# Linear attention block with conditional scale, shift and gated residual

A Trainium2 kernel in raw Bass, and a series of changes to it. Each change is traced through the code, then its result is given.

The kernel is written with explicit semaphores, one instruction stream per engine, and software-pipelines the B batch items: for item i the tensor engine projects keys, values and queries and forms the context while it finishes queries and outputs of items i - 1 and i - 2. The scalar engine normalises, exponentiates and copies out of PSUM, the vector engine does statistics, maxima, masks and most low halves of the split operands, and Pool computes reciprocal square roots, the context bias and the residual. Most buffers exist once, so most reuse is ordered by a counting semaphore whose threshold is computed from the item index. After the item loops, `silu`, `split_s`, `project_out`, `gate_o` and `add_residual` run per item, and the sync engine stores each item when `res_done` reaches it.

## The inputs

The reference program's inputs, by name, type and shape:

~~~text
x: float32 [8, 256, 256]
cond_1024: float32 [8, 256]
L0_cond_norm_g: float32 [256]
L0_cond_norm_b: float32 [256]
L0_cond_Wq: float32 [256, 256]
L0_cond_bq: float32 [256]
L0_cond_Wk: float32 [256, 256]
L0_cond_bk: float32 [256]
L0_cond_Wv: float32 [256, 256]
L0_cond_bv: float32 [256]
L0_cond_emb_W: float32 [256, 512]
L0_cond_emb_b: float32 [512]
L0_cond_sn_g: float32 [256]
L0_cond_sn_b: float32 [256]
L0_cond_out_W: float32 [256, 256]
L0_cond_out_b: float32 [256]
~~~

## The kernel

This version passes the check below.

~~~python
from contextlib import ExitStack
import numpy as np
import concourse.bass as bass
from concourse import mybir
F32 = mybir.dt.float32
F32R = mybir.dt.float32r
ALU = mybir.AluOpType
ACT = mybir.ActivationFunctionType
AX = mybir.AxisListType
P = 128
HEADS = 16
EPS = 1e-5
def linear_attention_block(nc, x, cond, wq, wk, wv, emb_w, out_w, out_b, vectors, bqv, out):
    B, N, D = x.shape
    T, C = N // P, D // P
    DH = D // HEADS
    HC = P // DH
    W = DH + 1
    assert T == 2 and C == 2 and B % 2 == 0 and B >= 8
    ctx = ExitStack()
    with ctx:
        def sb(name, shape, dt=F32):
            return ctx.enter_context(nc.sbuf_tensor(name, shape, dt))
        def psum(name, shape):
            return ctx.enter_context(nc.psum_tensor(name, shape, F32))
        def sem(name):
            return ctx.enter_context(nc.semaphore(name))
        w_raw = {n: sb(f"w{n}_raw", [P, C, D]) for n in "qkvo"}
        w_hi = {n: sb(f"w{n}_hi", [P, C, D], F32R) for n in "qkvo"}
        w_lo = {n: sb(f"w{n}_lo", [P, C, D], F32R) for n in "qkvo"}
        emb_sb = sb("emb_sb", [P, C, 2 * D])
        NV = 2 * B + 14
        vec = sb("vec", [P, NV])
        at = 2 * B
        cond_v = vec[:, 0:at].rearrange("p (b c) -> p c b", c=C)
        g_v, b_v, bk_v, sng_v, snb_v = (vec[:, at + 2 * k:at + 2 * k + 2] for k in range(5))
        embb_v = vec[:, at + 10:at + 14]
        bqv_row = sb("bqv_row", [1, 2, D])
        outb_bc = sb("outb_bc", [P, D])
        gate_bc = sb("gate_bc", [P, B, D])
        ident = sb("ident", [P, P])
        ones = sb("ones", [P, P])
        head_mask = sb("head_mask", [P, HC, W])
        minus_half = sb("minus_half", [P, 2])
        bias_sel = sb("bias_sel", [P, P], F32R)
        bias_row0 = sb("bias_row0", [P, P])
        bq_rows = sb("bq_rows", [P, D], F32R)
        bq_hi = sb("bq_hi", [P, D], F32R)
        ck_sb = sb("ck_sb", [P, C])
        cv_blk = sb("cv_blk", [P, C, HC, DH])
        silu_e = sb("silu_e", [P, C, B])
        silu_1e = sb("silu_1e", [P, C, B])
        silu_r = sb("silu_r", [P, C, B])
        silu_c = sb("silu_c", [P, C, B])
        emb_o = sb("emb_o", [P, 2 * C, B])
        scale1 = sb("scale1", [P, C, B])
        shift_t = sb("shift_t", [P, C, B])
        h_scale = sb("h_scale", [P, B, C])
        h_bias = sb("h_bias", [P, B, C])
        x_all = sb("x_all", [P, B, T, D])
        h_all = sb("h_all", [P, B, C, N])
        st1 = sb("st1", [P, T, 6])
        mv1 = sb("mv1", [P, T, 2])
        ve1 = sb("ve1", [P, T])
        rstd1 = sb("rstd1", [P, T])
        nmr1 = sb("nmr1", [P, T])
        xhat = sb("xhat", [P, T, D])
        xt_hi = sb("xt_hi", [P, 2, C, N], F32R)
        xt_lo = sb("xt_lo", [P, 2, C, N], F32R)
        kmax0 = sb("kmax0", [P, C])
        kmax = sb("kmax", [P, C])
        kbias = sb("kbias", [P, C])
        ksum = sb("ksum", [P, C])
        krec = sb("krec", [P, C])
        ek = sb("ek", [P, C, N])
        ek_tok = sb("ek_tok", [P, T, D])
        qmax = sb("qmax", [P, T, HEADS])
        q_sh = sb("q_sh", [P, T, D])
        eq = sb("eq", [P, C, N])
        v_tok = sb("v_tok", [P, T, D])
        ctx_m = sb("ctx_m", [P, C, HC, DH])
        ctx_bd = sb("ctx_bd", [P, C, HC, W])
        qrec = sb("qrec", [P, T, HEADS])
        y = sb("y", [P, T, D])
        st2 = sb("st2", [P, T, 6])
        mv2 = sb("mv2", [P, T, 2])
        ve2 = sb("ve2", [P, T])
        rstd2 = sb("rstd2", [P, T])
        yhat = sb("yhat", [P, T, D])
        gob = sb("gob", [P, D])
        s_f = sb("s_f", [P, B, C, N])
        s_hi = sb("s_hi", [P, B, C, N], F32R)
        s_lo = sb("s_lo", [P, B, C, N], F32R)
        o_g = sb("o_g", [P, 2, T, D])
        ps_x = psum("ps_x", [P, C, N])
        ps_k = psum("ps_k", [P, C, N])
        ps_q = psum("ps_q", [P, T, D])
        ps_v = psum("ps_v", [P, T, D])
        ps_t = psum("ps_t", [P, T, D])
        ps_cb = psum("ps_cb", [P, 512])
        ps_c = ps_cb[:, 0:C * P].rearrange("p (c n) -> p c n", c=C)
        ps_y = psum("ps_y", [P, 2, 512])
        ps_o = (ps_q, ps_v)
        x_in = [sem("x0_in"), sem("x1_in"), sem("x_rest_in")]
        w_in = {n: sem(f"w{n}_in") for n in "qkvo"}
        vec_in, row_in, gate_in, emb_in = sem("vec_in"), sem("row_in"), sem("gate_in"), sem("emb_in")
        row0_done = sem("row0_done")
        ident_done, mask_done, const_done = sem("ident_done"), sem("mask_done"), sem("const_done")
        w_hi_done, w_lo_done = sem("w_hi_done"), sem("w_lo_done")
        ck_mm_done, cqv_mm_done, emb_mm_done = sem("ck_mm_done"), sem("cqv_mm_done"), sem("emb_mm_done")
        ck_done, bq_rows_done = sem("ck_done"), sem("bq_rows_done")
        cv_done, silu_e_done, silu_c_done = sem("cv_done"), sem("silu_e_done"), sem("silu_c_done")
        small_done, affine_done = sem("small_done"), sem("affine_done")
        xt_mm, k_mm, q_mm, v_mm = sem("xt_mm"), sem("k_mm"), sem("q_mm"), sem("v_mm")
        ekt_mm, qt_mm, ctx_mm, y_mm, yt_mm = (sem(n) for n in ("ekt_mm", "qt_mm", "ctx_mm", "y_mm", "yt_mm"))
        st1_done, mv1_done = sem("st1_done"), sem("mv1_done")
        ve1_done, rstd1_done, xhat_done = sem("ve1_done"), sem("rstd1_done"), sem("xhat_done")
        nmr1_done = sem("nmr1_done")
        xt_hi_done, xt_lo_done = sem("xt_hi_done"), sem("xt_lo_done")
        kmax0_done, kmax_done, kbias_done = sem("kmax0_done"), sem("kmax_done"), sem("kbias_done")
        ek_done, ek_tok_done, krec_done = sem("ek_done"), sem("ek_tok_done"), sem("krec_done")
        qmax_done, q_sh_done, eq_done = sem("qmax_done"), sem("q_sh_done"), sem("eq_done")
        v_done, ctx_m_done, ctx_bd_done = sem("v_done"), sem("ctx_m_done"), sem("ctx_bd_done")
        qrec_done, y_done = sem("qrec_done"), sem("y_done")
        st2_done, mv2_done = sem("st2_done"), sem("mv2_done")
        ve2_done, rstd2_done, yhat_done = sem("ve2_done"), sem("rstd2_done"), sem("yhat_done")
        h_done, gob_done, xres_done = sem("h_done"), sem("gob_done"), sem("xres_done")
        s_f_done, s_hi_done, s_lo_done = sem("s_f_done"), sem("s_hi_done"), sem("s_lo_done")
        o_mm, o_g_done, res_done, stored = sem("o_mm"), sem("o_g_done"), sem("res_done"), sem("stored")
        x_dram = x.rearrange("b (p t) d -> p b t d", t=T)
        out_dram = out.rearrange("b (p t) d -> p b t d", t=T)
        block = ctx.enter_context(nc.Block())
        @block.sync
        def _(sp):
            sp.dma_start(x_all[:, 0, :, :], x_dram[:, 0, :, :]).then_inc(x_in[0], 16)
            sp.dma_start(w_raw["k"][:, :, :], wk.rearrange("(c p) n -> p c n", p=P)).then_inc(w_in["k"], 16)
            sp.dma_start(x_all[:, 1, :, :], x_dram[:, 1, :, :]).then_inc(x_in[1], 16)
            for n, w in (("v", wv), ("q", wq)):
                sp.dma_start(w_raw[n][:, :, :], w.rearrange("(c p) n -> p c n", p=P)).then_inc(w_in[n], 16)
            sp.dma_start(emb_sb[:, :, :], emb_w.rearrange("(c p) n -> p c n", p=P)).then_inc(emb_in, 16)
            sp.dma_start(x_all[:, 2:B, :, :], x_dram[:, 2:B, :, :]).then_inc(x_in[2], 16)
            sp.dma_start(w_raw["o"][:, :, :], out_w.rearrange("(c p) n -> p c n", p=P)).then_inc(w_in["o"], 16)
            sp.dma_start(gate_bc[:, :, :].rearrange("p b d -> p (b d)"),
                         cond.rearrange("b d -> (b d)").partition_broadcast(P)).then_inc(gate_in, 16)
            sp.dma_start(outb_bc[:, :], out_b.partition_broadcast(P)).then_inc(gate_in, 16)
            with sp.Fori(0, B) as b:
                sp.wait_ge(res_done, b + 1)
                sp.dma_start(out_dram[:, b, :, :], x_all[:, b, :, :]).then_inc(stored, 16)
            sp.wait_ge(stored, 16 * B)
        @block.tensor
        def _(pe):
            mm = nc.tensor.matmul
            def three_passes(dst, lhs_hi, lhs_lo, rhs_hi, rhs_lo, last=True):
                passes = [(l, r, c) for c in range(C)
                          for l, r in ((lhs_hi, rhs_hi), (lhs_hi, rhs_lo), (lhs_lo, rhs_hi))]
                for n, (l, r, c) in enumerate(passes):
                    ins = mm(dst, l(c), r(c), start=(n == 0), stop=(last and n == len(passes) - 1))
                return ins
            def keep_busy(n):
                for _ in range(n):
                    mm(ps_k[:, 0, 0:P], ones[:, :], ones[:, :], start=True, stop=True)
            def transpose_x(i):
                pe.wait_ge(xhat_done, i + 1)
                if not isinstance(i, int) or i >= 2:
                    pe.wait_ge(eq_done, i - 1)
                for c in range(C):
                    for t in range(T):
                        ins = nc.tensor.transpose(ps_x[:, c, t * P:(t + 1) * P],
                                                  xhat[:, t, c * P:(c + 1) * P], ident[:, :])
                ins.then_inc(xt_mm, 1)
            def project_k(i, par):
                pe.wait_ge(xt_hi_done, i + 1)
                pe.wait_ge(xt_lo_done, i + 1)
                for h in range(C):
                    cols = slice(h * P, (h + 1) * P)
                    ins = three_passes(ps_k[:, h, :],
                                       lambda c: w_hi["k"][:, c, cols], lambda c: w_lo["k"][:, c, cols],
                                       lambda c: xt_hi[:, par, c, :], lambda c: xt_lo[:, par, c, :])
                ins.then_inc(k_mm, 1)
            def project_v(i, par):
                for t in range(T):
                    toks = slice(t * P, (t + 1) * P)
                    ins = three_passes(ps_v[:, t, :],
                                       lambda c: xt_hi[:, par, c, toks], lambda c: xt_lo[:, par, c, toks],
                                       lambda c: w_hi["v"][:, c, :], lambda c: w_lo["v"][:, c, :])
                ins.then_inc(v_mm, 1)
            def project_q(i, par):
                for t in range(T):
                    toks = slice(t * P, (t + 1) * P)
                    three_passes(ps_q[:, t, :],
                                 lambda c: xt_hi[:, par, c, toks], lambda c: xt_lo[:, par, c, toks],
                                 lambda c: w_hi["q"][:, c, :], lambda c: w_lo["q"][:, c, :], last=False)
                    if isinstance(i, int) and i == 0 and t == 0:
                        pe.wait_ge(bq_rows_done, 3)
                    ins = mm(ps_q[:, t, :], bias_sel[:, :], bq_rows[:, :], start=False, stop=True)
                ins.then_inc(q_mm, 1)
            def transpose_ek(i):
                pe.wait_ge(ek_done, 2 * (i + 1))
                if not isinstance(i, int) or i >= 2:
                    pe.wait_ge(h_done, i - 1)
                for t in range(T):
                    for h in range(C):
                        ins = nc.tensor.transpose(ps_t[:, t, h * P:(h + 1) * P],
                                                  ek[:, h, t * P:(t + 1) * P], ident[:, :])
                ins.then_inc(ekt_mm, 1)
            def transpose_q(i):
                pe.wait_ge(q_sh_done, i + 1)
                for h in range(C):
                    for t in range(T):
                        ins = nc.tensor.transpose(ps_x[:, h, t * P:(t + 1) * P],
                                                  q_sh[:, t, h * P:(h + 1) * P], ident[:, :])
                ins.then_inc(qt_mm, 1)
            def context(i):
                pe.wait_ge(v_done, i + 1)
                pe.wait_ge(ek_tok_done, i + 1)
                if not isinstance(i, int) or i >= 1:
                    pe.wait_ge(ctx_m_done, 2 * i)
                for h in range(C):
                    cols = slice(h * P, (h + 1) * P)
                    for t in range(T):
                        ins = mm(ps_c[:, h, :], ek_tok[:, t, cols], v_tok[:, t, cols],
                                 start=(t == 0), stop=(t == T - 1))
                ins.then_inc(ctx_mm, 1)
            def attend(i):
                pe.wait_ge(eq_done, i + 1)
                pe.wait_ge(ctx_bd_done, i + 1)
                for t in range(T):
                    for h in range(C):
                        ins = mm(ps_y[:, t, h * HC * W:(h + 1) * HC * W], eq[:, h, t * P:(t + 1) * P],
                                 ctx_bd[:, h, :, :], start=True, stop=True)
                ins.then_inc(y_mm, 1)
            def transpose_y(i):
                pe.wait_ge(yhat_done, 2 * (i + 1))
                for h in range(C):
                    for t in range(T):
                        ins = nc.tensor.transpose(ps_t[:, h, t * P:(t + 1) * P],
                                                  yhat[:, t, h * P:(h + 1) * P], ident[:, :])
                ins.then_inc(yt_mm, 1)
            def step(i, par, last=False):
                project_k(i, par)
                transpose_q(i - 1)
                project_v(i, par)
                transpose_y(i - 2)
                if not last:
                    transpose_x(i + 1)
                attend(i - 1)
                transpose_ek(i)
                project_q(i, par)
                context(i)
            def project_out(b):
                pe.wait_ge(s_hi_done, b + 1)
                pe.wait_ge(s_lo_done, b + 1)
                if b >= 2:
                    pe.wait_ge(o_g_done, b - 1)
                for t in range(T):
                    toks = slice(t * P, (t + 1) * P)
                    ins = three_passes(ps_o[b % 2][:, t, :],
                                       lambda c: s_hi[:, b, c, toks], lambda c: s_lo[:, b, c, toks],
                                       lambda c: w_hi["o"][:, c, :], lambda c: w_lo["o"][:, c, :])
                ins.then_inc(o_mm, 1)
            pe.wait_ge(const_done, 2)
            keep_busy(12)
            pe.wait_ge(ident_done, 2)
            transpose_x(0)
            pe.wait_ge(vec_in, 16)
            pe.wait_ge(w_in["k"], 16)
            for h in range(C):
                for c in range(C):
                    ins = mm(ps_c[:, 1, h:h + 1], w_raw["k"][:, c, h * P:(h + 1) * P], b_v[:, c:c + 1],
                             start=(c == 0), stop=(c == C - 1))
            ins.then_inc(ck_mm_done, 1)
            pe.wait_ge(w_hi_done, 2)
            pe.wait_ge(w_lo_done, 2)
            project_k(0, 0)
            pe.wait_ge(w_hi_done, 4)
            pe.wait_ge(w_lo_done, 4)
            project_v(0, 0)
            transpose_x(1)
            pe.wait_ge(row_in, 16)
            pe.wait_ge(const_done, 2)
            for k, n in enumerate("qv"):
                pe.wait_ge(w_in[n], 16)
                for c in range(C):
                    mm(ps_y[:, 0, k * D:(k + 1) * D], b_v[:, c:c + 1].to_broadcast([P, P]),
                       w_raw[n][:, c, :], start=(c == 0), stop=False)
                mm(ps_y[:, 0, k * D:(k + 1) * D], ones[0:1, :], bqv_row[:, k, :],
                   start=False, stop=True).then_inc(cqv_mm_done, 1)
            transpose_ek(0)
            pe.wait_ge(w_hi_done, 6)
            pe.wait_ge(w_lo_done, 6)
            project_q(0, 0)
            pe.wait_ge(ck_done, 1)
            context(0)
            pe.wait_ge(silu_c_done, 1)
            pe.wait_ge(emb_in, 16)
            for j in range(2 * C):
                for c in range(C):
                    ins = mm(ps_y[:, 1, j * B:(j + 1) * B], emb_sb[:, c, j * P:(j + 1) * P],
                             silu_c[:, c, :], start=(c == 0), stop=(c == C - 1))
            ins.then_inc(emb_mm_done, 1)
            project_k(1, 1)
            transpose_q(0)
            project_v(1, 1)
            transpose_x(2)
            pe.wait_ge(affine_done, 2)
            attend(0)
            transpose_ek(1)
            project_q(1, 1)
            context(1)
            with pe.Fori(2, B - 3, 2) as i:
                step(i, 0)
                step(i + 1, 1)
            step(B - 2, 0)
            step(B - 1, 1, last=True)
            keep_busy(2)
            transpose_q(B - 1)
            keep_busy(3)
            attend(B - 1)
            keep_busy(4)
            pe.wait_ge(w_lo_done, 7)
            for b in range(B):
                project_out(b)
                if b == 0:
                    transpose_y(B - 2)
                if b == 2:
                    pe.wait_ge(h_done, B - 1)
                    transpose_y(B - 1)
        @block.vector
        def _(dve):
            def stats_x(i, t):
                dve.bn_stats(st1[:, t, :], x_all[:, i, t, :]).then_inc(st1_done, 1)
            def aggregate_x(i):
                dve.drain()
                for t in range(T):
                    dve.bn_aggr(mv1[:, t, :], st1[:, t, :]).then_inc(mv1_done, 1)
            def variance_x(i):
                dve.wait_ge(mv1_done, 2 * (i + 1))
                dve.tensor_scalar(ve1[:, :], mv1[:, :, 1], EPS, None, ALU.add).then_inc(ve1_done, 1)
            def mean_x(i):
                dve.wait_ge(rstd1_done, i + 1)
                if not isinstance(i, int) or i >= 1:
                    dve.wait_ge(xhat_done, i)
                dve.scalar_tensor_tensor(out=nmr1[:, :], in0=mv1[:, :, 0], scalar=-1.0, in1=rstd1[:, :],
                                         op0=ALU.mult, op1=ALU.mult).then_inc(nmr1_done, 1)
            def split_x(i, par):
                dve.wait_ge(xt_hi_done, i + 1)
                dve.tensor_tensor(xt_lo[:, par, :, :], ps_x[:, :, :], xt_hi[:, par, :, :].bitcast(F32),
                                  ALU.subtract).then_inc(xt_lo_done, 1)
            def k_max0(i):
                dve.wait_ge(k_mm, i + 1)
                dve.tensor_reduce(kmax0[:, :], ps_k[:, :, :], AX.X, ALU.max).then_inc(kmax0_done, 1)
            def k_max(i):
                dve.wait_ge(kmax0_done, i + 1)
                dve.tensor_tensor(kmax[:, :], kmax0[:, :], ck_sb[:, :], ALU.add).then_inc(kmax_done, 1)
            def k_bias(i):
                dve.wait_ge(kmax_done, i + 1)
                dve.tensor_tensor(kbias[:, :], ck_sb[:, :], kmax[:, :], ALU.subtract).then_inc(kbias_done, 1)
            def k_reciprocal(i):
                dve.wait_ge(ek_done, 2 * (i + 1))
                dve.reciprocal(krec[:, :], ksum[:, :]).then_inc(krec_done, 1)
            def q_max(i):
                dve.wait_ge(q_mm, i + 1)
                dve.tensor_reduce(qmax[:, :, :], ps_q[:, :, :].rearrange("p t (h d) -> p t h d", d=DH),
                                  AX.X, ALU.max).then_inc(qmax_done, 1)
            def q_shift(i):
                dve.wait_ge(qmax_done, i + 1)
                dve.tensor_tensor(q_sh[:, :, :].rearrange("p t (h d) -> p (t h) d", d=DH),
                                  ps_q[:, :, :].rearrange("p t (h d) -> p (t h) d", d=DH),
                                  qmax[:, :, :].rearrange("p t h -> p (t h)").unsqueeze(2)
                                  .to_broadcast([P, T * HEADS, DH]),
                                  ALU.subtract).then_inc(q_sh_done, 1)
            def mask_context(i):
                dve.wait_ge(ctx_mm, i + 1)
                dve.wait_ge(krec_done, i + 1)
                for h in range(C):
                    dve.scalar_tensor_tensor(out=ctx_m[:, h, :, :],
                                             in0=ps_c[:, h, :].rearrange("p (j d) -> p j d", d=DH),
                                             scalar=krec[:, h:h + 1], in1=head_mask[:, :, 0:DH],
                                             op0=ALU.mult, op1=ALU.mult).then_inc(ctx_m_done, 1)
            def scale_y(i):
                dve.wait_ge(y_mm, i + 1)
                heads = ps_y[:, :, 0:HEADS * W].rearrange("p t (h w) -> p t h w", w=W)
                dve.reciprocal(qrec[:, :, :], heads[:, :, :, DH]).then_inc(qrec_done, 1)
                dve.wait_ge(qrec_done, i + 1)
                dve.tensor_tensor(y[:, :, :].rearrange("p t (h d) -> p t h d", d=DH), heads[:, :, :, 0:DH],
                                  qrec[:, :, :].unsqueeze(3).to_broadcast([P, T, HEADS, DH]),
                                  ALU.mult).then_inc(y_done, 1)
            def stats_y(i):
                dve.wait_ge(y_done, i + 1)
                for t in range(T):
                    dve.bn_stats(st2[:, t, :], y[:, t, :]).then_inc(st2_done, 1)
            def aggregate_y(i):
                dve.drain()
                for t in range(T):
                    dve.bn_aggr(mv2[:, t, :], st2[:, t, :]).then_inc(mv2_done, 1)
            def variance_y(i):
                dve.wait_ge(mv2_done, 2 * (i + 1))
                dve.tensor_scalar(ve2[:, :], mv2[:, :, 1], EPS, None, ALU.add).then_inc(ve2_done, 1)
            def normalise_y(i, t):
                dve.wait_ge(rstd2_done, i + 1)
                dve.tensor_scalar(yhat[:, t, :], y[:, t, :], mv2[:, t, 0:1], rstd2[:, t:t + 1],
                                  ALU.subtract, ALU.mult).then_inc(yhat_done, 1)
            def step(i, par, last=False, stats=True):
                if not last:
                    mean_x(i + 1)
                q_max(i - 1)
                aggregate_y(i - 2)
                q_shift(i - 1)
                variance_y(i - 2)
                mask_context(i - 1)
                k_max0(i)
                normalise_y(i - 2, 0)
                k_max(i)
                normalise_y(i - 2, 1)
                k_bias(i)
                if stats:
                    stats_x(i + 2, 0)
                    stats_x(i + 2, 1)
                    aggregate_x(i + 2)
                    variance_x(i + 2)
                scale_y(i - 1)
                if not last:
                    split_x(i + 1, 1 - par)
                k_reciprocal(i)
                stats_y(i - 1)
            def split_s(b):
                dve.wait_ge(s_f_done, b + 1)
                dve.wait_ge(s_hi_done, b + 1)
                dve.tensor_tensor(s_lo[:, b, :, :], s_f[:, b, :, :], s_hi[:, b, :, :].bitcast(F32),
                                  ALU.subtract).then_inc(s_lo_done, 1)
            def gate_o(b):
                dve.wait_ge(o_mm, b + 1)
                if b >= 2:
                    dve.wait_ge(res_done, b - 1)
                dve.tensor_tensor(o_g[:, b % 2, :, :], ps_o[b % 2][:, :, :],
                                  gate_bc[:, b, :].unsqueeze(1).to_broadcast([P, T, D]),
                                  ALU.mult).then_inc(o_g_done, 1)
            def weight_lo(n, k):
                for c in range(C):
                    dve.wait_ge(w_hi_done, 2 * k + c + 1)
                    dve.scalar_tensor_tensor(out=w_lo[n][:, c, :], in0=w_raw[n][:, c, :], scalar=g_v[:, c:c + 1],
                                             in1=w_hi[n][:, c, :].bitcast(F32), op0=ALU.mult,
                                             op1=ALU.subtract).then_inc(w_lo_done, 1)
            def all_stats(i):
                dve.wait_ge(x_in[min(i, 2)], 16)
                for t in range(T):
                    stats_x(i, t)
                aggregate_x(i)
                variance_x(i)
            all_stats(0)
            mean_x(0)
            dve.wait_ge(vec_in, 16)
            weight_lo("k", 0)
            dve.wait_ge(silu_e_done, 1)
            dve.tensor_scalar(silu_1e[:, :, :], silu_e[:, :, :], 1.0, None, ALU.add).then_inc(small_done, 1)
            dve.wait_ge(small_done, 1)
            dve.reciprocal(silu_r[:, :, :], silu_1e[:, :, :]).then_inc(small_done, 1)
            all_stats(1)
            split_x(0, 0)
            dve.wait_ge(small_done, 2)
            dve.tensor_tensor(silu_c[:, :, :], silu_r[:, :, :], cond_v, ALU.mult).then_inc(silu_c_done, 1)
            mean_x(1)
            weight_lo("v", 1)
            dve.wait_ge(ck_mm_done, 1)
            dve.tensor_tensor(ck_sb[:, :], ps_c[:, 1, 0:C], bk_v, ALU.add).then_inc(ck_done, 1)
            dve.wait_ge(ck_done, 1)
            k_max0(0)
            k_max(0)
            k_bias(0)
            weight_lo("q", 2)
            split_x(1, 1)
            dve.wait_ge(cqv_mm_done, 2)
            dve.tensor_copy(bq_rows[0:64, :], ps_y[0:64, 0, 0:D]).then_inc(bq_rows_done, 1)
            dve.tensor_copy(bq_hi[64:P, :], ps_y[64:P, 0, 0:D]).then_inc(small_done, 1)
            dve.wait_ge(small_done, 3)
            dve.tensor_tensor(bq_rows[64:P, :], ps_y[64:P, 0, 0:D], bq_hi[64:P, :].bitcast(F32),
                              ALU.subtract).then_inc(bq_rows_done, 1)
            k_reciprocal(0)
            all_stats(2)
            dve.wait_ge(mask_done, 3)
            for h in range(C):
                ins = dve.tensor_tensor(cv_blk[:, h, :, :],
                                        ps_y[:, 0, D + h * P:D + (h + 1) * P].rearrange("p (j d) -> p j d", d=DH),
                                        head_mask[:, :, 0:DH], ALU.mult)
            ins.then_inc(cv_done, 1)
            q_max(0)
            mean_x(2)
            q_shift(0)
            mask_context(0)
            k_max0(1)
            dve.wait_ge(emb_mm_done, 1)
            dve.tensor_tensor(emb_o[:, :, :], ps_y[:, 1, 0:2 * C * B].rearrange("p (j b) -> p j b", b=B),
                              embb_v.unsqueeze(2).to_broadcast([P, 2 * C, B]), ALU.add).then_inc(small_done, 1)
            k_max(1)
            dve.wait_ge(small_done, 4)
            dve.tensor_scalar(scale1[:, :, :], emb_o[:, 0:C, :], 1.0, None, ALU.add).then_inc(small_done, 1)
            k_bias(1)
            dve.wait_ge(small_done, 5)
            dve.tensor_tensor(h_scale[:, :, :].rearrange("p b c -> p c b"), scale1[:, :, :],
                              sng_v.unsqueeze(2).to_broadcast([P, C, B]), ALU.mult).then_inc(affine_done, 1)
            dve.tensor_tensor(shift_t[:, :, :], scale1[:, :, :],
                              snb_v.unsqueeze(2).to_broadcast([P, C, B]), ALU.mult).then_inc(small_done, 1)
            stats_x(3, 0)
            dve.wait_ge(small_done, 6)
            dve.tensor_tensor(h_bias[:, :, :].rearrange("p b c -> p c b"), shift_t[:, :, :],
                              emb_o[:, C:2 * C, :], ALU.add).then_inc(affine_done, 1)
            stats_x(3, 1)
            aggregate_x(3)
            split_x(2, 0)
            variance_x(3)
            k_reciprocal(1)
            scale_y(0)
            stats_y(0)
            with dve.Fori(2, B - 3, 2) as i:
                step(i, 0)
                step(i + 1, 1)
            step(B - 2, 0, stats=False)
            step(B - 1, 1, last=True, stats=False)
            q_max(B - 1)
            aggregate_y(B - 2)
            q_shift(B - 1)
            variance_y(B - 2)
            mask_context(B - 1)
            normalise_y(B - 2, 0)
            normalise_y(B - 2, 1)
            split_s(0)
            scale_y(B - 1)
            split_s(1)
            stats_y(B - 1)
            aggregate_y(B - 1)
            variance_y(B - 1)
            dve.wait_ge(gate_in, 32)
            gate_o(0)
            split_s(2)
            gate_o(1)
            dve.wait_ge(yt_mm, B - 1)
            normalise_y(B - 1, 0)
            normalise_y(B - 1, 1)
            split_s(3)
            split_s(4)
            for b in range(2, B):
                gate_o(b)
                if b + 3 < B:
                    split_s(b + 3)
        @block.scalar
        def _(act):
            def normalise_x(i):
                act.wait_ge(nmr1_done, i + 1)
                if not isinstance(i, int) or i >= 1:
                    act.wait_ge(xt_mm, i)
                for t in range(T):
                    ins = nc.scalar.activation(xhat[:, t, :], x_all[:, i, t, :], ACT.Identity,
                                               scale=rstd1[:, t:t + 1], bias=nmr1[:, t:t + 1])
                ins.then_inc(xhat_done, 1)
            def hi_x(i, par):
                act.wait_ge(xt_mm, i + 1)
                if not isinstance(i, int) or i >= 2:
                    act.wait_ge(q_mm, i - 1)
                nc.scalar.activation(xt_hi[:, par, :, :], ps_x[:, :, :], ACT.Identity).then_inc(xt_hi_done, 1)
            def exp_k(i):
                act.wait_ge(kbias_done, i + 1)
                if not isinstance(i, int) or i >= 1:
                    act.wait_ge(ekt_mm, i)
                    act.wait_ge(krec_done, i)
                for h in range(C):
                    nc.scalar.activation(ek[:, h, :], ps_k[:, h, :], ACT.Exp, bias=kbias[:, h:h + 1],
                                         accum_out=ksum[:, h:h + 1]).then_inc(ek_done, 1)
            def copy_v(i):
                act.wait_ge(v_mm, i + 1)
                if not isinstance(i, int) or i >= 1:
                    act.wait_ge(ctx_mm, i)
                nc.scalar.activation(v_tok[:, :, :], ps_v[:, :, :], ACT.Identity).then_inc(v_done, 1)
            def copy_ek(i):
                act.wait_ge(ekt_mm, i + 1)
                nc.scalar.activation(ek_tok[:, :, :], ps_t[:, :, :], ACT.Identity).then_inc(ek_tok_done, 1)
            def exp_q(i):
                act.wait_ge(qt_mm, i + 1)
                if not isinstance(i, int) or i >= 1:
                    act.wait_ge(y_mm, i)
                nc.scalar.activation(eq[:, :, :], ps_x[:, :, :], ACT.Exp).then_inc(eq_done, 1)
            def affine_y(i):
                act.wait_ge(yt_mm, i + 1)
                for h in range(C):
                    ins = nc.scalar.activation(h_all[:, i, h, :], ps_t[:, h, :], ACT.Identity,
                                               scale=h_scale[:, i, h:h + 1], bias=h_bias[:, i, h:h + 1])
                ins.then_inc(h_done, 1)
            def step(i, par, second=False, last=False):
                if not last:
                    normalise_x(i + 1)
                exp_q(i - 1)
                exp_k(i)
                if not second:
                    affine_y(i - 2)
                copy_v(i)
                if not last:
                    hi_x(i + 1, 1 - par)
                copy_ek(i)
            def silu(b):
                nc.scalar.activation(s_f[:, b, :, :], h_all[:, b, :, :], ACT.Silu).then_inc(s_f_done, 1)
                nc.scalar.activation(s_hi[:, b, :, :], h_all[:, b, :, :], ACT.Silu).then_inc(s_hi_done, 1)
            def weight_hi(n):
                act.wait_ge(w_in[n], 16)
                for c in range(C):
                    nc.scalar.activation(w_hi[n][:, c, :], w_raw[n][:, c, :], ACT.Identity,
                                         scale=g_v[:, c:c + 1]).then_inc(w_hi_done, 1)
            act.dma_start(vec[:, :], vectors).then_inc(vec_in, 16)
            act.dma_start(bqv_row[:, :, :], bqv).then_inc(row_in, 16)
            act.wait_ge(vec_in, 16)
            nc.scalar.activation(silu_e[:, :, :], cond_v, ACT.Exp, scale=-1.0).then_inc(silu_e_done, 1)
            weight_hi("k")
            normalise_x(0)
            hi_x(0, 0)
            weight_hi("v")
            normalise_x(1)
            exp_k(0)
            weight_hi("q")
            hi_x(1, 1)
            copy_v(0)
            copy_ek(0)
            act.wait_ge(w_in["o"], 16)
            nc.scalar.activation(w_hi["o"][:, :, :], w_raw["o"][:, :, :], ACT.Identity).then_inc(w_hi_done, 1)
            step(1, 1, second=True)
            act.wait_ge(affine_done, 2)
            with act.Fori(2, B - 3, 2) as i:
                step(i, 0)
                step(i + 1, 1)
            step(B - 2, 0)
            step(B - 1, 1, last=True)
            exp_q(B - 1)
            act.wait_ge(h_done, B - 2)
            silu(0)
            silu(1)
            silu(2)
            affine_y(B - 2)
            silu(3)
            silu(4)
            silu(5)
            affine_y(B - 1)
            act.wait_ge(h_done, B)
            with act.Fori(6, B) as b:
                silu(b)
        @block.gpsimd
        def _(pool):
            def power(rstd, ve):
                return nc.gpsimd.tensor_tensor(rstd[:, :], ve[:, :], minus_half[:, :], ALU.pow)
            def rstd_x(i):
                pool.wait_ge(ve1_done, i + 1)
                if not isinstance(i, int) or i >= 1:
                    pool.wait_ge(xhat_done, i)
                power(rstd1, ve1).then_inc(rstd1_done, 1)
            def rstd_y(i):
                pool.wait_ge(ve2_done, i + 1)
                power(rstd2, ve2).then_inc(rstd2_done, 1)
            def finish_context(i):
                pool.wait_ge(ctx_m_done, 2 * (i + 1))
                for h in range(C):
                    ins = nc.gpsimd.tensor_tensor(ctx_bd[:, h, :, 0:DH], ctx_m[:, h, :, :],
                                                  cv_blk[:, h, :, :], ALU.add)
                ins.then_inc(ctx_bd_done, 1)
            def residual(i):
                pool.wait_ge(xhat_done, i + 1)
                if not isinstance(i, int) or i >= 1:
                    pool.wait_ge(xres_done, i)
                nc.gpsimd.tensor_tensor(gob[:, :], gate_bc[:, i, :], outb_bc[:, :], ALU.mult).then_inc(gob_done, 1)
                pool.wait_ge(gob_done, i + 1)
                nc.gpsimd.tensor_tensor(x_all[:, i, :, :], x_all[:, i, :, :],
                                        gob[:, :].unsqueeze(1).to_broadcast([P, T, D]),
                                        ALU.add).then_inc(xres_done, 1)
            def step(i, stats=True):
                rstd_y(i - 2)
                finish_context(i - 1)
                if stats:
                    rstd_x(i + 2)
                residual(i - 1)
            def add_residual(b, par):
                pool.wait_ge(o_g_done, b + 1)
                nc.gpsimd.tensor_tensor(x_all[:, b, :, :], o_g[:, par, :, :], x_all[:, b, :, :],
                                        ALU.add).then_inc(res_done, 1)
            nc.gpsimd.memset(ones[:, :], 1.0).then_inc(const_done, 1)
            nc.gpsimd.memset(minus_half[:, :], -0.5).then_inc(const_done, 1)
            nc.gpsimd.memset(ident[:, :], 0.0).then_inc(ident_done, 1)
            pool.wait_ge(ident_done, 1)
            nc.gpsimd.affine_select(out=ident[:, :], in_=ident[:, :], compare_op=ALU.not_equal, fill=1.0, base=0,
                                    pattern=[[-1, P]], channel_multiplier=1).then_inc(ident_done, 1)
            pool.wait_ge(const_done, 2)
            nc.gpsimd.affine_select(out=bias_row0[:, :], in_=ones[:, :], compare_op=ALU.is_equal, fill=0.0, base=0,
                                    pattern=[[0, P]], channel_multiplier=1).then_inc(row0_done, 1)
            pool.wait_ge(row0_done, 1)
            nc.gpsimd.affine_select(out=bias_sel[:, :], in_=bias_row0[:, :], compare_op=ALU.not_equal, fill=1.0,
                                    base=-64, pattern=[[0, P]], channel_multiplier=1).then_inc(bq_rows_done, 1)
            nc.gpsimd.memset(head_mask[:, :, :], 1.0).then_inc(mask_done, 1)
            pool.wait_ge(mask_done, 1)
            for n, (sign, base) in enumerate(((1, 0), (-1, DH - 1))):
                nc.gpsimd.affine_select(out=head_mask[:, :, :], in_=head_mask[:, :, :], compare_op=ALU.is_ge,
                                        fill=0.0, base=base, pattern=[[-sign * DH, HC], [0, W]],
                                        channel_multiplier=sign).then_inc(mask_done, 1)
                pool.wait_ge(mask_done, n + 2)
            rstd_x(0)
            for h in range(C):
                nc.gpsimd.tensor_copy(ctx_bd[:, h, :, DH:W], head_mask[:, :, DH:W]).then_inc(const_done, 1)
            pool.wait_ge(const_done, 4)
            rstd_x(1)
            rstd_x(2)
            pool.wait_ge(w_hi_done, 7)
            nc.gpsimd.tensor_tensor(w_lo["o"][:, :, :], w_raw["o"][:, :, :], w_hi["o"][:, :, :].bitcast(F32),
                                    ALU.subtract).then_inc(w_lo_done, 1)
            pool.wait_ge(cv_done, 1)
            finish_context(0)
            rstd_x(3)
            pool.wait_ge(gate_in, 32)
            residual(0)
            with pool.Fori(2, B - 2) as i:
                step(i)
            step(B - 2, stats=False)
            step(B - 1, stats=False)
            rstd_y(B - 2)
            finish_context(B - 1)
            residual(B - 1)
            rstd_y(B - 1)
            pool.wait_ge(xres_done, B)
            with pool.Fori(0, B - 1, 2) as b:
                add_residual(b, 0)
                add_residual(b + 1, 1)
def kernel(**inputs):
    import concourse.bacc as bacc
    from concourse.bass_utils import run_bass_kernel_spmd
    a = {n.removeprefix("L0_cond_"): np.ascontiguousarray(v) for n, v in inputs.items()}
    vectors = [a[n].reshape(-1, P) for n in ("cond_1024", "norm_g", "norm_b", "bk", "sn_g", "sn_b", "emb_b")]
    a["vectors"] = np.ascontiguousarray(np.concatenate(vectors).T)
    a["bqv"] = np.stack([a["bq"], a["bv"]])[None]
    nc = bacc.Bacc("TRN2", target_bir_lowering=False, num_devices=1)
    arrays, args = {}, []
    for name in ("x", "cond_1024", "Wq", "Wk", "Wv", "emb_W", "out_W", "out_b", "vectors", "bqv"):
        arrays[f"in_{name}"] = a[name]
        args.append(nc.dram_tensor(f"in_{name}", a[name].shape, mybir.dt.from_np(a[name].dtype),
                                   kind="ExternalInput").ap())
    args.append(nc.dram_tensor("out_0", a["x"].shape, F32, kind="ExternalOutput").ap())
    linear_attention_block(nc, *args)
    r = run_bass_kernel_spmd(nc, [arrays], core_ids=[0])
    return r.results[0]["out_0"]
~~~

## The check

Each version is built for the chip and then run in the instruction-level simulator with its race detector on. The run must end, and the outputs must be finite and agree with the reference within bounds. A version can fail by a data race (a PSUM bank conflict among them), a semaphore race, a deadlock, NaN or inf, wrong values, a read of memory that it has not written, or a refusal by the build. The simulator fills memory that was never written with NaN and refuses most reads of bytes that still belong to an earlier tile.

## Change 1, to the kernel above

~~~diff
--- before.py
+++ after.py
@@ -236,11 +236,12 @@
                         ins = nc.tensor.transpose(ps_t[:, h, t * P:(t + 1) * P],
                                                   yhat[:, t, h * P:(h + 1) * P], ident[:, :])
                 ins.then_inc(yt_mm, 1)
-            def step(i, par, last=False):
+            def step(i, par, second=False, last=False):
                 project_k(i, par)
                 transpose_q(i - 1)
+                if not second:
+                    transpose_y(i - 2)
                 project_v(i, par)
-                transpose_y(i - 2)
                 if not last:
                     transpose_x(i + 1)
                 attend(i - 1)
@@ -258,8 +259,6 @@
                                        lambda c: s_hi[:, b, c, toks], lambda c: s_lo[:, b, c, toks],
                                        lambda c: w_hi["o"][:, c, :], lambda c: w_lo["o"][:, c, :])
                 ins.then_inc(o_mm, 1)
-            pe.wait_ge(const_done, 2)
-            keep_busy(12)
             pe.wait_ge(ident_done, 2)
             transpose_x(0)
             pe.wait_ge(vec_in, 16)
@@ -312,11 +311,8 @@
                 step(i + 1, 1)
             step(B - 2, 0)
             step(B - 1, 1, last=True)
-            keep_busy(2)
             transpose_q(B - 1)
-            keep_busy(3)
             attend(B - 1)
-            keep_busy(4)
             pe.wait_ge(w_lo_done, 7)
             for b in range(B):
                 project_out(b)
~~~

The tensor engine's `step` now issues `transpose_y(i - 2)` before `project_v(i, par)`, under a new `second` flag, and the `keep_busy` calls and the opening `const_done` wait are removed. Two things are to be checked: whether `ps_t` has been read by `copy_ek(i - 1)` and `yhat_done` can be reached before `project_v(i, par)` is issued, and whether `ones` is still written before every remaining matmul that reads it.

`copy_ek(i - 1)` reads `ps_t` and raises `ek_tok_done` to i. `context(i - 1)`, the last tensor-engine call before `step(i, par)`, waits for that value, so everything in the step stands behind it and `ps_t` is free. No caller passes `second`, so `transpose_y(i - 2)` always runs; it waits for `yhat_done` at 2(i - 1). Ahead of `normalise_y(i - 2, 1)` the vector engine needs, beside what `mean_x(i + 1)` takes from the other engines' preceding steps, `q_mm` and `ctx_mm` at i from the preceding step, `k_mm` at i + 1 from `project_k(i, par)`, issued earlier, and `rstd2_done` at i - 1, which Pool derives from `variance_y(i - 2)`. None of these needs `project_v(i, par)`. `transpose_ek(i)` still waits for `h_done` at i - 1, so `affine_y(i - 2)` has read `ps_t` before it is overwritten.

Of the matmul lines still issued, one reads `ones`, the one with `ones[0:1, :]`, and `pe.wait_ge(const_done, 2)` stands before its loop. The first two increments are the fills of `ones` and `minus_half`; the third follows `pool.wait_ge(const_done, 2)`. The value 2 therefore means that `ones` is written.

Verdict: it passes the check.

Result: the version passed the check.

## Change 2, on top of change 1

~~~diff
--- before.py
+++ after.py
@@ -239,9 +239,9 @@
             def step(i, par, second=False, last=False):
                 project_k(i, par)
                 transpose_q(i - 1)
+                project_v(i, par)
                 if not second:
                     transpose_y(i - 2)
-                project_v(i, par)
                 if not last:
                     transpose_x(i + 1)
                 attend(i - 1)
@@ -259,6 +259,8 @@
                                        lambda c: s_hi[:, b, c, toks], lambda c: s_lo[:, b, c, toks],
                                        lambda c: w_hi["o"][:, c, :], lambda c: w_lo["o"][:, c, :])
                 ins.then_inc(o_mm, 1)
+            pe.wait_ge(const_done, 2)
+            keep_busy(12)
             pe.wait_ge(ident_done, 2)
             transpose_x(0)
             pe.wait_ge(vec_in, 16)
@@ -311,8 +313,11 @@
                 step(i + 1, 1)
             step(B - 2, 0)
             step(B - 1, 1, last=True)
+            keep_busy(0)
             transpose_q(B - 1)
+            keep_busy(0)
             attend(B - 1)
+            keep_busy(0)
             pe.wait_ge(w_lo_done, 7)
             for b in range(B):
                 project_out(b)
@@ -533,9 +538,10 @@
             normalise_y(B - 1, 0)
             normalise_y(B - 1, 1)
             split_s(3)
-            split_s(4)
             for b in range(2, B):
                 gate_o(b)
+                if b == 2:
+                    split_s(b + 2)
                 if b + 3 < B:
                     split_s(b + 3)
         @block.scalar
~~~

`project_v` again precedes `transpose_y`, `keep_busy(12)` and its wait return, three `keep_busy(0)` calls are added, and `split_s(4)` moves behind `gate_o(2)`. Two things are to be checked: whether the `keep_busy(12)` matmuls read a finished `ones` and write `ps_k` while nothing else uses it, and whether `gate_o(2)` can complete with only `split_s(0)` to `split_s(3)` issued before it.

`const_done` receives its first two increments from the fills of `ones` and `minus_half`; the later two stand behind `pool.wait_ge(const_done, 2)`. `pe.wait_ge(const_done, 2)` precedes `keep_busy(12)`, so its matmuls read a finished `ones`. They write `ps_k[:, 0, 0:P]`, whose first reader, `k_max0(0)`, waits for `k_mm` at 1. That increment sits on the last matmul of `project_k(0, 0)`, later on the tensor engine, whose matmuls complete in program order. Nothing else uses `ps_k` during the fill.

`gate_o(2)` waits for `o_mm` at 3 and `res_done` at 1. `project_out(2)` needs `s_hi_done` and `s_lo_done` at 3 and `o_g_done` at 1; `split_s(0)` to `split_s(3)` give `s_lo_done` 4, and `gate_o(0)` gives the last. `add_residual(0)` needs only that same `o_g_done` value once Pool's own chain, fed by the earlier `variance_y(B - 1)`, is finished. With `b == 2` the loop then issues `split_s(4)` and `split_s(5)`, so each index runs once, in order, and `project_out(4)` finds its count of 5.

Verdict: it passes the check.

Result: the version passed the check.

## Change 3, to the kernel above

~~~diff
--- before.py
+++ after.py
@@ -682,6 +682,7 @@
             pool.wait_ge(ident_done, 1)
             nc.gpsimd.affine_select(out=ident[:, :], in_=ident[:, :], compare_op=ALU.not_equal, fill=1.0, base=0,
                                     pattern=[[-1, P]], channel_multiplier=1).then_inc(ident_done, 1)
+            nc.gpsimd.memset(ones[:, :], 1.0).then_inc(const_done, 1)
             pool.wait_ge(const_done, 2)
             nc.gpsimd.affine_select(out=bias_row0[:, :], in_=ones[:, :], compare_op=ALU.is_equal, fill=0.0, base=0,
                                     pattern=[[0, P]], channel_multiplier=1).then_inc(row0_done, 1)
@@ -709,13 +710,13 @@
             rstd_x(3)
             pool.wait_ge(gate_in, 32)
             residual(0)
+            residual(1)
+            rstd_y(0)
             with pool.Fori(2, B - 2) as i:
                 step(i)
             step(B - 2, stats=False)
             step(B - 1, stats=False)
-            rstd_y(B - 2)
             finish_context(B - 1)
-            residual(B - 1)
             rstd_y(B - 1)
             pool.wait_ge(xres_done, B)
             with pool.Fori(0, B - 1, 2) as b:
~~~

The Pool engine fills `ones` a second time with another `const_done` increment, calls `residual(1)` and `rstd_y(0)` before its loop, and drops `rstd_y(B - 2)` and `residual(B - 1)` after it. Two things are to be checked: whether the second fill of `ones` is ordered against its readers and the `const_done` thresholds, and whether `residual` and `rstd_y` run exactly once per index.

The first fill of `ones` and the fill of `minus_half` bring `const_done` to 2. `pe.wait_ge(const_done, 2)` then passes and the twelve `keep_busy(12)` matmuls read all of `ones`. Pool goes on to `ident`, having waited only for its own `ident_done` at 1, and issues the second `memset` of `ones`. The matmuls carry no `then_inc`, and Pool has waited on no tensor-engine semaphore, so nothing orders this write behind those reads. This is a data race on `ones`. The second fill replaces 1.0 by 1.0 and `project_k(0, 0)` overwrites the sums unread, but the order of the accesses is still open.

The extra increment also lets `pool.wait_ge(const_done, 4)` pass after one of the two `ctx_bd` copies, and the index counts are wrong as well. The loop and the two later steps cover `residual(1)` to `residual(B - 2)` and `rstd_y(0)` to `rstd_y(B - 3)`. The added calls run `residual(1)` and `rstd_y(0)` twice, while `residual(B - 1)` and `rstd_y(B - 2)` never run, although `xres_done` still reaches B. Those calls stand after `pool.wait_ge(gate_in, 32)`, far behind the second fill, so the race on `ones` is met first.

Verdict: it fails with a data race.

Result: the version failed with a data race.

~~~text
RaceCondition: Single-core race (core 0)
WRITE(ones) without proper synchronization with prior op READ(ones) which is PE instruction #9, but this WRITE is only synchronized with PE instructions through #0.
Prior Instruction I-95 :  PE Matmult out=[dt.float32@ps_k_set:[[512, 128], [1, 128]]] in=[dt.float32@ones_set:[[128, 128], [1, 128]], dt.float32@ones_set:[[128, 128], [1, 128]]] start_tensor_calc=True stop_tensor_calc=True tile_size=(128, 128) tile_position=(0, 0) 
Current Instruction I-1428 :  PL Memset out=[dt.float32@ones_set:[[128, 128], [1, 128]]] mode=Const constant=1065353216  update:S[const_done]++1
~~~
